# A change to a kernel

A Trainium2 kernel in raw Bass. Each change is traced through the code before it is run; then its result is given, and at the end why.

## The inputs

From the reference program:

~~~python
kernel_name = 'mk_seq_postln_d1_jaxref_r8_9aef4d'
~~~

The reference program's inputs, by name, type and shape:

~~~text
L0_attn_x: float32 [2, 2048, 128]
L0_attn_Wq: float32 [128, 512]
L0_attn_Wk: float32 [128, 512]
L0_attn_Wv: float32 [128, 128]
L0_attn_Wb: float32 [128, 4]
L0_attn_Wg: float32 [128, 128]
L0_attn_Wo: float32 [128, 128]
L0_attn_norm_w: float32 [32]
L0_ffn_gate_w: float32 [8, 128]
L0_ffn_w1: float32 [8, 128, 448]
L0_ffn_w2: float32 [8, 448, 128]
L0_ffn_w3: float32 [8, 128, 448]
~~~

## The kernel

This version passes the check below. Parts that the changes do not touch are left out, as marked.

~~~python
from contextlib import ExitStack
import numpy as np
import concourse.bass as bass
from concourse import mybir
F32 = mybir.dt.float32
F32R = mybir.dt.float32r
BF16 = mybir.dt.bfloat16
I32 = mybir.dt.int32
U32 = mybir.dt.uint32
ALU = mybir.AluOpType
ACT = mybir.ActivationFunctionType
AX = mybir.AxisListType
P = 128
B, S, D = 2, 2048, 128
H, DK, DV = 4, 128, 32
E, F, TOPK = 8, 448, 2
CAP = int(S * TOPK / E * 1.25)
FC, FT = F // P, F % P
HID = 2 * FC + 1
NT = B * S // P
NP = NT // B
U = B * H
ROWS = B * E * CAP
SPARE = 4 * P
CT = CAP // P
HALF = CAP // 2
# ... lines 27 to 33 stand in the diff
XW = D + E
XS_ZEROS = ROWS // P // 8
# ... lines 36 to 45 stand in the diff
PLACE = {f: i for i, f in enumerate(FILLS)}
def bank(kind, n, part=0):
    return PLACE[kind, n, part] % 3
def group_of(n):
    return n if n < 2 else n // 2 + 1
def chunks_in(q):
    return (q,) if q < 2 else (2 * q - 2, 2 * q - 1)
def rows_in(q):
    return slice(64 * q, 64 * q + 64) if q < 2 else slice(0, P)
def at_group(what, n):
    if 0 <= n < NP and n == chunks_in(group_of(n))[-1]:
        what(group_of(n))
def at(what, n, *rest):
    if 0 <= n < NP:
        what(n, *rest)
def wait(eng, sem, value):
    if isinstance(value, int) and value <= 0:
        return
    eng.wait_ge(sem, value)
# ... lines 65 to 98 left out
def flipped(k):
    return (XB, slice(0, YT * P), slice(0, YT * P)) if k == 0 else (REST, slice(256, 512), slice(YT * P, CAP))
def build(nc, x, xT, WkT, WqT, Wvb, Wg, Wo, norm_w, gateT, w13_in, w2, out):
    xs_d = nc.dram_tensor("slots_in", (ROWS + SPARE, W), F32, kind="Internal").ap()
    x1_d = nc.dram_tensor("x1_store", (NT * P + 2 * CAP, D), F32, kind="Internal").ap()
# ... lines 104 to 109 left out
    with ctx:
        def sb(name, shape, dt=F32):
            return ctx.enter_context(nc.sbuf_tensor(name, shape, dt))
        def sem(name):
            return ctx.enter_context(nc.semaphore(name))
        ps = ctx.enter_context(nc.psum_tensor("ps", [P, 8, 512], F32))
# ... lines 116 to 134 left out
        ids = sb("ids", [P, NP, B, TOPK])
# ... lines 136 to 149 left out
        xk = sb("xk", [P, B, NP, D])
        y = sb("y", [P, YR, B, H, P])
        gq = sb("gq", [P, 2, B, H, P])
        PT = sb("PT", [P, 2, U, P])
        V = sb("V", [P, VR, B, H * DV])
# ... lines 155 to 176 left out
        x32 = sb("x32", [P, U, 32])
        z64 = sb("z64", [P, U, 32])
        x64 = sb("x64", [P, H, 64])
        z128 = sb("z128", [P, H, 64])
        TT = sb("TT", [P, U, P])
# ... lines 182 to 204 left out
        idxf = sb("idxf", [P, 2, TOPK])
        oh = sb("oh", [P, 2, TOPK, E])
        M = sb("M", [P, 2, B, E], BF16)
        pr = sb("pr", [P, 2, TOPK, E])
        cnt = sb("cnt", [P, 4])
        sc = sb("sc", [P, 4])
        sl = sb("sl", [P, 4])
        sv = sb("sv", [P, 4])
        rs = sb("rs", [P, 2])
        wv = sb("wv", [P, 2, TOPK])
        slot = sb("slot", [P, 2, 4], U32)
        w13 = sb("w13", [P, 2, 2, F])
        w13h = sb("w13h", [P, 2, 2, F], F32R)
# ... lines 218 to 225 stand in the diff
                    for k in (0, 1))
        wgs = [w_[:, 2 * H * D:2 * H * D + H * DV] for w_ in wide]
        xhs, xls = (x_[:].rearrange("p a c -> p (a c)").rearrange("p (r b t) -> p r b t", r=XR, b=B)
                    for x_ in (xeTh, xeTl))
        hb = sb("hb", [P, 2, FC + 1, CAP])
        A = hb[:].rearrange("p a c t -> p (a c t)")[:, 0:AR * U * P].rearrange("p (r u t) -> p r u t", r=AR, u=U)
        filled_s = sb("filled_s", [P, CT])
        row_m = sb("row_m", [P, CT])
        row_k = sb("row_k", [P, CT])
        row_f = sb("row_f", [P, CT])
        row = sb("row", [P, 2, CT], U32)
        gs = sb("gs", [P, 2, CT])
        ye = xk[:, 1, 0:2 * CT].rearrange("p (a i) d -> p a i d", a=2)
# ... lines 239 to 267 left out
        emptied = {"y": (y_free, 2), "v": (v_out, 1), "kk": (a_out, 2), "gq": (gq_out, 2), "g": (g_out, 1),
                   "kq": (pt_out, 2)}
# ... lines 270 to 288 left out
        x32_out = sem("x32_out")
# ... lines 290 to 293 left out
        t64_out = sem("t64_out")
# ... lines 295 to 297 left out
        z128_out = sem("z128_out")
        w128_mm = sem("w128_mm")
        t128_out = sem("t128_out")
# ... lines 301 to 303 left out
        r_out = sem("r_out")
# ... lines 305 to 309 left out
        zs_out = sem("zs_out")
# ... lines 311 to 326 left out
        acc_read = sem("acc_read")
# ... lines 328 to 360 left out
        G1 = NP // LG
# ... lines 362 to 372 left out
        def _(sp):
# ... lines 374 to 386 left out
            def load_xk(k):
                some = slice(k * NP // XK_CHUNKS, (k + 1) * NP // XK_CHUNKS)
# ... lines 389 to 408 left out
            def send_blocks(n):
# ... lines 410 to 415 left out
                for k in range(4):
                    sp.dma_start(ad_d[k::4, 0:1024].rearrange("u (r c) -> r u c", c=32),
                                 A[32 * k:32 * k + 32, n % AR, :, 32 * k:32 * k + 32]).then_inc(a_st, 16)
# ... lines 419 to 434 left out
                sp.dma_start(w2s[:, we, 0:FC], w2[bass.ds(e, 1), 0:FC * P].rearrange("o (c p) d -> p (o c) d", p=P)
                             ).then_inc(w2_ld[we], 16)
                sp.dma_start(w2s[FT:P, we, FC], w2[bass.ds(e, 1), FC * P:F].rearrange("o p d -> p (o d)")
                             ).then_inc(w2_ld[we], 16)
            def store_x1(p):
                sp.wait_ge(x1_ready, p + 1)
                sp.dma_start(tile_of(x1_d[0:NT * P], p), x1[:, p % 2, :, 0, 0:D]).then_inc(x1_st[p % 2], 16)
            for p in range(NP + LAST):
                if p == 3:
                    send_inverse(0)
                at(load_blocks, p - 1)
                if p == 4:
                    send_inverse(1)
# ... lines 448 to 454 stand in the diff
                    load_xk((4, 7, 11, 15).index(p))
                at(send_blocks, p)
                if p == NP + 1:
                    load_weights(0, 0)
                    load_weights(1, 1)
            xs_n = xs_d[0:ROWS, :].rearrange("(n p i) d -> n p i d", p=P, i=CT)
            def load_slots(n, par):
                wait(sp, xeT_mm, n - 1)
                wait(sp, row_ready, n - 1)
                sp.dma_start(xe[:, par], xs_n[bass.ds(n, 1)].rearrange("o p i d -> p (o i) d")).then_inc(xe_ld[par], 16)
            sp.wait_ge(scat[0], 64 * (NP // 2))
            sp.wait_ge(scat[1], 64 * (NP // 2 - 1))
            for n in range(4):
# ... lines 468 to 504 left out
        def _(pe):
            mm = nc.tensor.matmul
# ... lines 507 to 513 left out
            def have_x(n):
                pe.wait_ge(xT_ld[n * XT_CHUNKS // NP], 16)
            def setup_keys():
                pe.wait_ge(wk_ld, 16)
                for h in range(H):
                    last = mm(ps[:, LV, D * h:D * h + D], wkT[:, h, :], wkT[:, h, :], start=True, stop=True)
                last.then_inc(setup_mm, 1)
            def setup_rest():
                pe.wait_ge(w_ld, 16 * (4 + H))
                for h in range(H):
                    last = mm(ps[:, ZA, D * h:D * h + D], wqT[:, h, :], wkT[:, h, :], start=True, stop=True)
                last.then_inc(setup_mm, 1)
                pe.wait_ge(consts_dve, 1)
                mm(ps[:, MB, 0:E], avg[:], gt[:], start=True, stop=True).then_inc(setup_mm, 1)
# ... lines 528 to 531 left out
                mm(ps[:, OB, 256:256 + E], woT[:], rx[:, D:XW], start=True, stop=True).then_inc(setup_mm, 1)
            def products(to, whole, parts, n):
                if n < XF:
                    return mm(to, whole, xTs[:, :, cols(n)], start=True, stop=True)
                hi, lo = parts
                r = n % XR
                mm(to, hi, xhs[:, r], start=True, stop=False)
                mm(to, hi, xls[:, r], start=False, stop=False)
                return mm(to, lo, xhs[:, r], start=False, stop=True)
            def keys(n, g):
                have_x(n)
                if n >= XF:
                    pe.wait_ge(xl_made, n - XF + 1)
# ... lines 545 to 550 left out
            def values(n):
                to = free_bank("v", n)
                for b in range(B):
                    last = mm(ps[:, to, VW * b:VW * b + VW], xTs[:, b, cols(n)], wvb[:], start=True, stop=True)
                last.then_inc(fill_mm, 1)
            def key_key(n, b):
                pe.wait_ge(y_free, 2 * n + 2)
                to = free_bank("kk", n, b)
                mm(ps[:, to, :], xTs[:, b, cols(n)], y[:, n % YR, b].rearrange("p h t -> p (h t)"),
                   start=True, stop=True).then_inc(fill_mm, 1)
            def queries(n, g):
                if n == 0:
                    pe.wait_ge(setup_act, 2)
                to = free_bank("gq", n, g)
                for k in range(2):
                    last = products(ps[:, to, 256 * k:256 * k + 256].rearrange("p (b t) -> p b t", b=B),
                                    Nq[:, 2 * g + k, :], [w_[:, 2 * g + k, :] for w_ in Nqs], n)
                last.then_inc(fill_mm, 1)
            def key_query(n, b):
                pe.wait_ge(gq_out, 2 * n + 2)
                to = free_bank("kq", n, b)
                mm(ps[:, to, :], xTs[:, b, cols(n)], gq[:, n % 2, b].rearrange("p h t -> p (h t)"),
                   start=True, stop=True).then_inc(fill_mm, 1)
            def gate_in(n):
                to = free_bank("g", n)
# ... lines 576 to 582 stand in the diff
                        s = slice(32 * k, 32 * k + 32)
                        last = mm(ps[s, LV, 16 * u:16 * u + 16], A[s, n % AR, u, s], xh[s, n % 2, u, :],
                                  start=True, stop=True)
                last.then_inc(z32_mm, 1)
            def w_32(n):
                pe.wait_ge(z32_out, n + 1)
                apart(pe)
                for u in range(U):
                    for k in range(4):
                        s = slice(32 * k, 32 * k + 32)
                        last = mm(ps[s, LV, 256 + 16 * u:256 + 16 * u + 16], xi[s, n % 2, u, :], z32[s, u, :],
                                  start=True, stop=True)
                last.then_inc(w32_mm, 1)
            def z_64(n):
                pe.wait_ge(x32_out, n + 1)
                apart(pe)
                for u in range(U):
                    for m in range(2):
                        s, t = slice(64 * m, 64 * m + 32), slice(64 * m + 32, 64 * m + 64)
                        last = mm(ps[s, LV, 32 * u:32 * u + 32], A[t, n % AR, u, s], x32T[t, n % 2, u, :],
                                  start=True, stop=True)
                last.then_inc(z64_mm, 1)
            def w_64(n):
                pe.wait_ge(z64_out, n + 1)
                apart(pe)
                for u in range(U):
                    for m in range(2):
                        s = slice(64 * m, 64 * m + 32)
                        last = mm(ps[s, LV, 256 + 32 * u:256 + 32 * u + 32], x32[s, u, :], z64[s, u, :],
                                  start=True, stop=True)
                last.then_inc(w64_mm, 1)
# ... lines 614 to 624 stand in the diff
                pe.wait_ge(z128_out, n + 1)
                pe.wait_ge(x64_act, n + 1)
                pe.wait_ge(x64_dve, n + 1)
                apart(pe)
# ... lines 629 to 635 stand in the diff
                if p:
                    pe.wait_ge(zs_out, p)
                    pe.wait_ge(d_out, p)
                else:
                    pe.wait_ge(consts_dve, 1)
                apart(pe)
                for b in range(B):
                    for h in range(H):
                        last = mm(ps[DV * h:DV * h + DV, CB, P * b:P * b + P], Zs[:, b, DV * h:DV * h + DV],
                                  y[:, p % YR, b, h, :], start=True, stop=True)
                last.then_inc(ks_mm, 1)
            def turn_keys(p):
                pe.wait_ge(ks_out, p + 1)
                for b in range(B):
                    last = nc.tensor.transpose(ps[:, CB, 256 + P * b:256 + P * b + P], KSt[:, b, :], ident[:])
                last.then_inc(tr1_mm, 1)
            def deltas(p):
                pe.wait_ge(r_out, p + 1)
                pe.wait_ge(t128_out, p + 1)
                apart(pe)
                for u in range(U):
                    b, h = u // H, u % H
                    last = mm(ps[DV * h:DV * h + DV, CB, P * b:P * b + P], R[:, u, :], TT[:, u, :],
                              start=True, stop=True)
                last.then_inc(dT_mm, 1)
            def turn_deltas(p):
                pe.wait_ge(dT_out, p + 1)
                for b in range(B):
                    last = nc.tensor.transpose(ps[:, CB, 256 + P * b:256 + P * b + P], dT[:, b, :], ident[:])
                last.then_inc(tr2_mm, 1)
            def state_queries(p):
                wait(pe, orms_out, p)
                apart(pe)
                for b in range(B):
                    for h in range(H):
                        mm(ps[DV * h:DV * h + DV, OB, P * b:P * b + P], Zs[:, b, DV * h:DV * h + DV],
                           gq[:, p % 2, b, h, :], start=(b == 0), stop=False, skip_group_check=True)
            def new_state(p):
# ... lines 674 to 680 stand in the diff
                    last = mm(ps[:, ZA, P * b:P * b + P], xk[:, b, p, :],
                              dl[:, H * b:H * b + H, :].rearrange("p h d -> p (h d)"),
                              start=(p == 0 and b == 0), stop=True, skip_group_check=True)
                last.then_inc(z_mm, 1)
            def outputs(p):
                pe.wait_ge(d_out, p + 1)
                pe.wait_ge(pt_out, 2 * p + 2)
                apart(pe)
                for u in range(U):
                    b, h = u // H, u % H
                    last = mm(ps[DV * h:DV * h + DV, OB, P * b:P * b + P], dl[:, u, :], PT[:, p % 2, u, :],
                              start=False, stop=True, skip_group_check=True)
                last.then_inc(o_mm, 1)
            def head_sums(p):
                pe.wait_ge(o_out, p + 1)
                mm(ps[:, OB, 256:512], heads[:], osq[:], start=True, stop=True).then_inc(sum_mm, 1)
            def project_x(p):
                if p:
                    pe.wait_ge(x1_ready, p)
                else:
                    pe.wait_ge(setup_dve, 4)
                for b in range(B):
                    mm(ps[:, MB, XW * b:XW * b + XW], xTs[:, b, cols(p)], rx[:], start=(b == 0), stop=False,
                       skip_group_check=True)
            def project(p):
                pe.wait_ge(og_out, p + 1)
                for b in range(B):
                    last = mm(ps[:, MB, XW * b:XW * b + XW], og[:, P * b:P * b + P], wox[:], start=False, stop=True,
                              skip_group_check=True)
                last.then_inc(proj_mm, 1)
            def count(p):
                if p:
# ... lines 713 to 719 stand in the diff
                for _ in range(n):
                    mm(ps[:, CB, 0:P], ident[:], ident[:], start=True, stop=True)
            setup_keys()
            pe.wait_ge(wv_ld, 16)
# ... lines 724 to 763 stand in the diff
                return nc.tensor.transpose(ps[:, at, to:to + P], xe[:, par, i, 0:D], ident[:])
            def flip_first():
                for k, tiles in enumerate((range(YT), range(YT, CT))):
                    pe.wait_ge(xe_first[k], 16)
                    for i in tiles:
                        last = turn_tile(0, i)
                    last.then_inc(xeT_mm if k else xeT_first, 1)
            def flip(n, par):
                pe.wait_ge(xe_ld[par], 8 * n + 8 * par)
                pe.wait_ge(xl_ready, 2 * n)
                wait(pe, ye_ready, CT * (n - 1))
                for i in range(CT):
                    last = turn_tile(par, i)
                last.then_inc(xeT_mm, 1)
            def hidden(n, e, we, par, first=False):
# ... lines 779 to 783 left out
                for s in range(8):
# ... lines 785 to 788 left out
                    for k, c in enumerate((c1, c3)):
# ... lines 790 to 798 left out
                        for t, (w_, x_) in enumerate(((wh, xeTh), (wh, xeTl), (wl, xeTh))):
                            last = mm(ps[:, HB[fill % 5], 0:HALF], w_[:, P * c:P * c + P], x_[:, par, cols],
                                      start=(t == 0), stop=(t == 2))
                    last.then_inc(h_mm, 1)
            def down(n, e, we, par, ahead=True):
# ... lines 804 to 806 left out
                for i in range(CT):
# ... lines 808 to 811 left out
                    for c in range(FC + 1):
                        last = mm(result_at(i), hb[:, par, c, P * i:P * i + P], w2s[:, we, c, :],
# ... lines 814 to 816 left out
            pe.wait_ge(slot_ready, NP)
# ... lines 818 to 835 left out
        def _(act):
            link = Link(act, link_act)
            af = nc.scalar.activation
# ... lines 839 to 842 left out
            def keys_out(n, g):
                src = filled("y", n, g)
                wait(act, ks_mm, n - YR + 1)
                af(y[:, n % YR, :, 2 * g:2 * g + 2, :].rearrange("p b h t -> p h b t"),
                   ps[:, src, :].rearrange("p (h b t) -> p h b t", h=2, b=B), ACT.Copy).then_inc(y_free, 1)
            def values_out(n):
# ... lines 849 to 851 left out
                af(eb[:, n % 2], both[:, :, H * DV:VW], ACT.Exp, scale=-1.0).then_inc(den_out, 1)
                wait(act, vk_out, n - VR + 1)
                af(V[:, n % VR], both[:, :, 0:H * DV], ACT.Copy).then_inc(v_out, 1)
            def key_key_out(n, b):
                src = filled("kk", n, b)
                wait(act, z128_mm, n - AR + 1)
                af(A[:, n % AR, H * b:H * b + H, :], ps[:, src, :].rearrange("p (h t) -> p h t", h=H),
                   ACT.Copy).then_inc(a_out, 1)
            def queries_out(n, g):
                src = filled("gq", n, g)
                wait(act, o_mm, n - 1)
                af(gq[:, n % 2, :, 2 * g:2 * g + 2, :].rearrange("p b h t -> p h b t"),
                   ps[:, src, :].rearrange("p (h b t) -> p h b t", h=2, b=B), ACT.Copy).then_inc(gq_out, 1)
            def gate_out(n):
                src = filled("g", n)
                wait(act, silu_out, n)
                af(G[:], ps[:, src, 0:2 * P], ACT.Copy)
                af(eg[:], ps[:, src, 0:2 * P], ACT.Exp, scale=-1.0).then_inc(g_out, 1)
            def gate_sigmoid(n):
                act.wait_ge(g_out, n + 1)
                link(af(lsg[:], eg[:], ACT.Ln, bias=one[:]))
                af(sg[:], lsg[:], ACT.Exp, scale=-1.0).then_inc(sg_out, 1)
            def key_norms(n):
                act.wait_ge(ss_ld, 16 * n + 16)
                wait(act, vk_out, n - 1)
                link(af(lns[:], ssd[:, n % 3], ACT.Ln, bias=tiny[:]))
                af(sq[:, n % 2], lns[:], ACT.Exp, scale=0.5).then_inc(sq_out, 1)
            def deltas_out(p):
                act.wait_ge(dT_mm, p + 1)
                af(dT[:], ps[:, CB, 0:256].rearrange("p (b t) -> p b t", b=B), ACT.Copy).then_inc(dT_out, 1)
            def deltas_turned(p):
                act.wait_ge(tr2_mm, p + 1)
                wait(act, o_mm, p)
                af(dl[:].rearrange("p u d -> p (u d)"), ps[:, CB, 256:512], ACT.Copy).then_inc(d_out, 1)
            def t_diag(n):
                act.wait_ge(x32_out, n + 1)
                wait(act, dT_mm, n)
                for k in range(4):
                    s = slice(32 * k, 32 * k + 32)
                    last = af(TT[s, :, 32 * k:32 * k + 32], x32T[s, n % 2], ACT.Copy)
                last.then_inc(tdiag_out, 1)
            def x64_diag(n):
                wait(act, w128_mm, n)
                for b in range(B):
                    for k in range(2):
                        s = slice(32 * k, 32 * k + 32)
                        last = af(x64[64 * b + 32 * k:64 * b + 32 * k + 32, :, 32 * k:32 * k + 32],
                                  x32[s, H * b:H * b + H, :], ACT.Copy)
                last.then_inc(x64_act, 1)
# ... lines 901 to 912 stand in the diff
                act.wait_ge(o_mm, p + 1)
                wait(act, og_out, p)
                af(osq[:], ps[:, OB, 0:2 * P], ACT.Square)
                af(o[:], ps[:, OB, 0:2 * P], ACT.Copy).then_inc(o_out, 1)
            def head_norms(p):
                act.wait_ge(sum_mm, p + 1)
                link(af(oln[:], ps[:, OB, 256:512], ACT.Ln, scale=1.0 / DV, bias=eps[:]))
                af(orms[:], oln[:], ACT.Exp, scale=-0.5).then_inc(orms_out, 1)
            def x1_rstd(p):
                act.wait_ge(ve_out, p + 1)
                link(af(vl[:], ve[:], ACT.Ln))
                af(rstd[:], vl[:], ACT.Exp, scale=-0.5).then_inc(rstd_out, 1)
            def softmax(p):
                act.wait_ge(nm_out, p + 1)
                for j in range(2):
                    last = af(e8[:, j, :], v8[:, j, :], ACT.Exp, scale=rstd[:, j:j + 1], bias=nm[:, j:j + 1],
                              accum_out=es[:, j:j + 1])
                last.then_inc(e8_out, 1)
            def w_high(e, we, k):
                act.wait_ge(ew_ld[we], 8 * e + 16 - 8 * we)
                wait(act, h_mm, 16 * (e - 1))
                af(w13h[:, we, k, :], w13[:, we, k, :], ACT.Copy).then_inc(wh_ready, 1)
            def clear(p, i):
                k = 6 * (p - 6) + i - 2
                if 0 <= k < XS_ZEROS:
                    act.dma_start(xs_d[k * 8 * P:(k + 1) * 8 * P, :].rearrange("(p r) d -> p (r d)", p=P),
                                  zeros[:]).then_inc(xs_zero, 16)
                if k == XS_ZEROS:
                    act.dma_start(xs_d[ROWS:ROWS + SPARE, :].rearrange("(p r) d -> p (r d)", p=P),
                                  zeros[:, 0:SPARE // P * W]).then_inc(xs_zero, 16)
            def x_high(n):
                act.wait_ge(xT_ld[n * XT_CHUNKS // NP], 16)
                if n >= XF + XR:
                    act.wait_ge(fill_mm, PLACE["gq", n - XR, 1] + 1)
                af(xhs[:, n % XR], xTs[:, :, cols(n)], ACT.Copy).then_inc(xh_made, 1)
            def weights_high():
                af(Mks[0], Mk[:], ACT.Copy)
                af(wgs[0], wg[:], ACT.Copy)
                af(Nqs[0], Nq[:], ACT.Copy).then_inc(split_act, 1)
# ... lines 952 to 997 stand in the diff
                    at, cols, to = flipped(k)
                    af(xeTh[:, 0, to], ps[:, at, cols], ACT.Copy).then_inc(xeT_ready, 1)
            def turn(n, par):
                act.wait_ge(xeT_mm, n + 1)
                wait(act, h_mm, 8 * (n - 1))
                for k in (1, 0):
                    at, cols, to = flipped(k)
                    af(xeTh[:, par, to], ps[:, at, cols], ACT.Copy).then_inc(xeT_ready, 1)
            def gate(n, s):
                act.wait_ge(h_mm, 8 * n + s + 1)
                wait(act, h_ready, 8 * n + s - 3)
                src, to = (slice(0, P), slice(0, P)) if s % 4 else (slice(0, FT), slice(FT, P))
                af(hs[to, s % 4, :], ps[src, HB[fill_of(s) % 5], 0:HALF], ACT.Silu).then_inc(hs_ready, 1)
            def y_out(n, par):
                wait(act, y_back[par], CT * (8 * n - 8 * par))
                act.wait_ge(row_ready, n + 1)
                for i in range(CT):
                    if i in (0, YT):
                        act.wait_ge(y_mm, 2 * n + 1 + i // YT)
                    af(ye[:, par, i, :], result_at(i), ACT.Identity,
# ... lines 1018 to 1038 left out
            def normal(g):
                act.wait_ge(scale_ready, place_of(g, BY_ACT))
                for t in range(SCALED[g]):
                    rows = rows_l[:, LG * g + t, :]
                    last = af(rows, rows, ACT.Identity, scale=rstd_l[:, g, t:t + 1], bias=off_l[:, g, t:t + 1])
                last.then_inc(last_ready, 1)
            def root(g):
                act.wait_ge(var_ready, g + 1)
                link(af(ln_l[:, g], ve_l[:, g], ACT.Ln))
                af(rstd_l[:, g], ln_l[:, g], ACT.Exp, scale=-0.5).then_inc(rstd_ready, 1)
# ... lines 1049 to 1056 left out
        def _(dve):
            link = Link(dve, link_dve)
            v = nc.vector
            for t in (TT, xi, Zs, x64):
# ... lines 1061 to 1072 left out
            for k in range(4):
                link(v.tensor_scalar(spare[:, k:k + 1], pcol[:], float(ROWS + P * k), None, ALU.add))
                link(v.tensor_scalar(shift[:, k:k + 1], spare[:, k:k + 1], -1.0, float(k // TOPK * CAP - 1),
# ... lines 1076 to 1090 left out
            def inverse_in(n):
# ... lines 1092 to 1097 left out
            def z32_copy(n):
                dve.wait_ge(z32_mm, n + 1)
                wait(dve, w32_mm, n)
                v.tensor_scalar(z32[:], ps[:, LV, 0:128].rearrange("p (u c) -> p u c", u=U), low[:], None,
                                ALU.mult).then_inc(z32_out, 1)
            def x32_copy(n):
                dve.wait_ge(w32_mm, n + 1)
                dve.wait_ge(xh_out, n + 1)
                link(v.tensor_tensor(x32T[:, n % 2, :, 16:32], xh[:, n % 2],
                                     ps[:, LV, 256:384].rearrange("p (u c) -> p u c", u=U), ALU.subtract))
                wait(dve, w64_mm, n)
                wait(dve, x64_act, n)
                v.transpose(x32[:].rearrange("p u c -> p (u c)"),
                            x32T[:, n % 2].rearrange("p u c -> p (u c)")).then_inc(x32_out, 1)
            def z64_copy(n):
                dve.wait_ge(z64_mm, n + 1)
                for m in range(2):
                    s = slice(64 * m, 64 * m + 32)
                    last = v.tensor_copy(z64[s], ps[s, LV, 0:256].rearrange("p (u c) -> p u c", u=U))
                last.then_inc(z64_out, 1)
            def t64_copy(n):
                dve.wait_ge(w64_mm, n + 1)
                wait(dve, dT_mm, n)
                for m in (1, 0):
                    s = slice(64 * m, 64 * m + 32)
                    last = v.tensor_scalar(TT[s, :, 64 * m + 32:64 * m + 64],
                                           ps[s, LV, 256:512].rearrange("p (u c) -> p u c", u=U), -1.0, None, ALU.mult)
                last.then_inc(t64_out, 1)
            def x64_turned(n):
                dve.wait_ge(t64_out, n + 1)
                wait(dve, w128_mm, n)
                for u in range(U):
                    b, h = u // H, u % H
                    last = v.transpose(x64[64 * b + 32:64 * b + 64, h, 0:32], TT[0:32, u, 32:64])
                last.then_inc(x64_dve, 1)
            def keys_read(p):
                dve.wait_ge(ks_mm, p + 1)
                v.tensor_copy(KSt[:], ps[:, CB, 0:256].rearrange("p (b t) -> p b t", b=B)).then_inc(ks_out, 1)
            def residues(p):
# ... lines 1137 to 1139 left out
                v.tensor_tensor(R[:], Vk[:, p % 2], ps[:, CB, 256:512].rearrange("p (u d) -> p u d", u=U),
                                ALU.subtract).then_inc(r_out, 1)
            def state_copy(p):
                dve.wait_ge(z_mm, p + 1)
                v.tensor_copy(Zs[:], ps[:, ZA, 0:256].rearrange("p (b c) -> p b c", b=B)).then_inc(zs_out, 1)
            def scale_blocks(q):
# ... lines 1146 to 1158 left out
            def solve_first():
                dve.wait_ge(c2_out, 1)
                r = rows_in(0)
                for j in range(15):
                    m = 15 - j
                    pr_ = prod[r, 0:m * (j + 1)].rearrange("p (i c) -> p i c", c=j + 1)
                    link(v.tensor_tensor(pr_, bc(a16[r, j + 1:, j], 2, j + 1), bc(xs[r, 0, j, 0:j + 1], 1, m), ALU.mult))
                    link(v.tensor_tensor(xs[r, 0, j + 1:, 0:j + 1], xs[r, 0, j + 1:, 0:j + 1], pr_, ALU.subtract))
                v.tensor_copy(xs[r, 1], xs[r, 0].rearrange("p r c -> p c r")).then_inc(solved_first, 1)
            def masked(n, b):
                dve.wait_ge(fill_mm, PLACE["kq", n, b] + 1)
                wait(dve, o_mm, n - 1)
                v.tensor_tensor(PT[:, n % 2, H * b:H * b + H, :],
                                ps[:, bank("kq", n, b), :].rearrange("p (h t) -> p h t", h=H),
                                bc(upper[:], 1, H), ALU.mult).then_inc(pt_out, 1)
            def gated_values(p):
# ... lines 1175 to 1177 left out
            def gated_out(p):
# ... lines 1179 to 1183 left out
            def normalise(p):
# ... lines 1185 to 1198 left out
            def experts(p):
# ... lines 1200 to 1208 left out
            def offsets(p):
# ... lines 1210 to 1212 left out
            def x1_out(p, which=range(2)):
# ... lines 1214 to 1223 left out
            def place(p):
                dve.wait_ge(cum_mm, p + 1)
                acc = ps[:, ZA, 256:256 + B * E].rearrange("p (j e) -> p j e", j=B)
                v.tensor_tensor(pr[:], oh[:], bc(acc, 2, TOPK), ALU.mult).then_inc(acc_read, 1)
                dve.wait_ge(acc_read, p + 1)
                link(v.tensor_reduce(cnt[:], pr[:].rearrange("p j k e -> p (j k) e"), AX.X, ALU.add))
                link(v.tensor_tensor(sc[:], cnt[:], shift[:], ALU.add))
                link(v.scalar_tensor_tensor(out=sl[:], in0=idxf[:].rearrange("p j k -> p (j k)"), scalar=float(B * CAP),
                                            in1=sc[:], op0=ALU.mult, op1=ALU.add))
                link(v.scalar_tensor_tensor(out=sv[:], in0=cnt[:], scalar=float(CAP), in1=sl[:], op0=ALU.is_le,
# ... lines 1234 to 1238 left out
                v.scalar_tensor_tensor(out=x1[:, p % 2, :, :, D + 1], in0=cnt[:].rearrange("p (j k) -> p j k", j=B),
                                       scalar=float(CAP), in1=wv[:], op0=ALU.is_le,
                                       op1=ALU.mult).then_inc(slot_ready, 1)
            def w_low(e, we, k):
                dve.wait_ge(wh_ready, 2 * e + k + 1)
                wait(dve, h_mm, 16 * (e - 1))
                v.tensor_tensor(w13l[:, we, k, :], w13[:, we, k, :], w13h[:, we, k, :].bitcast(F32),
                                ALU.subtract).then_inc(wl_ready, 1)
            def x_rest(n):
                dve.wait_ge(xh_made, n - XF + 1)
                if n >= XF + XR:
                    dve.wait_ge(fill_mm, PLACE["gq", n - XR, 1] + 1)
                v.tensor_tensor(xls[:, n % XR], xTs[:, :, cols(n)], xhs[:, n % XR].bitcast(F32),
                                ALU.subtract).then_inc(xl_made, 1)
            def weights_low():
                dve.wait_ge(split_act, 1)
                for parts, whole in ((Mks, Mk[:]), (wgs, wg[:]), (Nqs, Nq[:])):
                    last = v.tensor_tensor(parts[1], whole, parts[0].bitcast(F32), ALU.subtract)
# ... lines 1257 to 1296 stand in the diff
                    wait(dve, y_mm, 2 * (n - 1))
                c, c3, g = chunks_of(s)
                rows_ = slice(0, P) if c3 else slice(FT, P)
                at = HB[(fill_of(s) + (1 if c3 else 0)) % 5]
                v.tensor_tensor(hb[rows_, par, c, HALF * g:HALF * g + HALF], ps[rows_, at, 0:HALF], hs[rows_, s % 4, :],
                                ALU.mult).then_inc(h_ready, 1)
            def rows(n, par, first=False):
                if first:
                    for k in range(2):
                        dve.wait_ge(xe_first[k], 16)
                else:
                    dve.wait_ge(xe_ld[par], 8 * n + 8 * par)
                v.tensor_scalar(filled_s[:], xe[:, par, :, D], 0.0, None, ALU.is_gt)
# ... lines 1310 to 1316 left out
            def x_low(n, par, parts=(1, 0)):
                for i, k in enumerate(parts):
                    dve.wait_ge(xeT_ready, 2 * n + 1 + i)
                    at, turned, cols = flipped(k)
                    v.tensor_tensor(xeTl[:, par, cols], ps[:, at, turned], xeTh[:, par, cols].bitcast(F32),
                                    ALU.subtract).then_inc(xl_ready, 1)
            def unit(e, we, par, ahead=True, clear=False, first=False):
                n = 2 * e + par
                rows(n, par, first)
                for s in range(8):
                    gated(n, par, s)
                    if clear and s == 1:
                        v.memset(hb[0:FT, par, FC, :], 0.0)
                    if ahead and s == 5:
                        w_low(e + 1, 1 - we, par)
# ... lines 1332 to 1334 left out
            for e in range(2):
                for par in range(2):
                    unit(e, e, par, clear=e == 0, first=(e, par) == (0, 0))
# ... lines 1338 to 1378 left out
        def _(pool):
# ... lines 1380 to 1395 left out
            g.iota(ids[:], pattern=[[P, NP], [S, B], [0, TOPK]], base=1, channel_multiplier=1,
# ... lines 1397 to 1411 left out
            def scatter(p):
                last = p == NP - 1
# ... lines 1414 to 1427 left out
            def silu_of(n):
                pool.wait_ge(sg_out, n + 1)
                wait(pool, og_out, n - 1)
                g.tensor_tensor(silu[:, n % 2], G[:], sg[:], ALU.mult).then_inc(silu_out, 1)
            def scaled_values(n):
                pool.wait_ge(sq_out, n + 1)
                pool.wait_ge(v_out, n + 1)
                wait(pool, r_out, n - 1)
                g.tensor_tensor(Vk[:, n % 2], V[:, n % VR].rearrange("p j (h d) -> p (j h) d", h=H),
                                bc(sq[:, n % 2], 2, DV), ALU.mult).then_inc(vk_out, 1)
            for p in range(NP + LAST):
                if p == 1:
                    scaled_values(0)
                    pool.wait_ge(vk_out, 1)
                if p:
# ... lines 1443 to 1452 stand in the diff
                pool.wait_ge(row_ready, n + 1)
                wait(pool, y_back[par], CT * (8 * n - 8 * par))
                for i in range(CT):
                    pool.wait_ge(ye_ready, CT * n + i + 1)
                    apart(pool)
                    g.indirect_dma_start(out=x1_d[:, :], in_=ye[:, par, i, :], in_offset=None,
                                         out_offset=bass.IndirectOffsetOnAxis(ap=row[:, par, i:i + 1], axis=0),
                                         compute_op=ALU.add).then_inc(y_back[par], 16)
            for par in range(2):
                send_back(par, par)
            with pool.Fori(1, E) as i:
                for par in range(2):
                    send_back(2 * i + par, par)
# ... lines 1466 to 1496 left out
~~~

## The check

Each version is built for the chip and then run in the instruction-level simulator with its race detector on. The run must end, and the outputs must be finite and agree with the reference within bounds. A version can fail by a data race, a semaphore race, a deadlock, NaN or inf, wrong values, a read of memory that it has not written, or a refusal by the build. The simulator fills memory that was never written with NaN and refuses most reads of bytes that still belong to an earlier tile.

## Change 1, to the kernel above

~~~diff
--- before.py
+++ after.py
@@ -27,7 +27,7 @@
 W = D + 2
 EPS = 1e-5
 LG = 4
-XF, XR = 5, 5
+XF, XR = 5, 6
 SCALE = DK ** -0.5
 BLK = 16 * 32 + 16
 VW = H * DV + H
@@ -36,10 +36,10 @@
 XT_CHUNKS = 4
 XK_CHUNKS = 4
 LV, ZA, CB, OB, MB = 3, 4, 5, 6, 7
-STEP_FILLS = (("v", 1, 0), ("kk", 1, 0), ("kq", 5, 1), ("g", 4, 0), ("gq", 4, 0), ("gq", 4, 1), ("kk", 1, 1),
-              ("y", 0, 0), ("kq", 4, 0), ("y", 0, 1))
-LAST = 9
-YR, AR, VR = 4, 4, 4
+STEP_FILLS = (("v", 1, 0), ("kk", 1, 0), ("kk", 1, 1), ("kq", 6, 1), ("g", 5, 0), ("gq", 5, 0), ("gq", 5, 1),
+              ("y", 0, 0), ("y", 0, 1), ("kq", 5, 0))
+LAST = 10
+YR, AR, VR = 5, 5, 4
 def order_of_fills():
     return [(kind, p - back, part) for p in range(NP + LAST) for kind, back, part in STEP_FILLS if 0 <= p - back < NP]
 FILLS = order_of_fills()
@@ -218,8 +218,8 @@
         w13l = sb("w13l", [P, 2, 2, F], F32R)
         w2s = sb("w2s", [P, 2, FC + 1, D])
         xe = sb("xe", [P, 2, CT, W])
-        xeTh = sb("xeTh", [P, 2, CAP], F32R)
-        xeTl = sb("xeTl", [P, 2, CAP], F32R)
+        xeTh = sb("xeTh", [P, 2, XR * P], F32R)
+        xeTl = sb("xeTl", [P, 2, XR * P], F32R)
         hs = sb("hs", [P, 4, HALF])
         wide = [w_[:].rearrange("p a k f -> p (a k f)") for w_ in (w13h, w13l)]
         Mks, Nqs = ([w_[:, H * D * k:H * D * k + H * D].rearrange("p (h d) -> p h d", h=H) for w_ in wide]
@@ -448,7 +448,7 @@
                 if p > 4:
                     at_group(send_inverse, p - 2)
                 at(load_inverse, p - 3)
-                at(store_x1, p - 6)
+                at(store_x1, p - 7)
                 if p in (3, 5, 8):
                     load_xT(1 + (3, 5, 8).index(p))
                 if p in (4, 7, 11, 15):
@@ -576,7 +576,7 @@
                 products(ps[:, to, 0:2 * P].rearrange("p (b t) -> p b t", b=B), wg[:], wgs, n).then_inc(fill_mm, 1)
             def z_32(n):
                 pe.wait_ge(xh_out, n + 1)
-                wait(pe, t128_out, n)
+                wait(pe, t64_out, n)
                 apart(pe)
                 for u in range(U):
                     for k in range(4):
@@ -614,11 +614,12 @@
             def z_128(n):
                 pe.wait_ge(tdiag_out, n + 1)
                 pe.wait_ge(t64_out, n + 1)
+                pe.wait_ge(r_out, n + 1)
                 apart(pe)
                 for h in range(H):
                     for b in range(B):
                         u, s = H * b + h, slice(64 * b, 64 * b + 64)
-                        last = mm(ps[s, LV, 64 * h:64 * h + 64], A[64:128, n % AR, u, 0:64], TT[64:128, u, 64:128],
+                        last = mm(ps[s, CB, 64 * h:64 * h + 64], A[64:128, n % AR, u, 0:64], TT[64:128, u, 64:128],
                                   start=True, stop=True)
                 last.then_inc(z128_mm, 1)
             def w_128(n):
@@ -629,7 +630,7 @@
                 for h in range(H):
                     for b in range(B):
                         s = slice(64 * b, 64 * b + 64)
-                        last = mm(ps[s, LV, 256 + 64 * h:256 + 64 * h + 64], x64[s, h, :], z128[s, h, :],
+                        last = mm(ps[s, CB, 256 + 64 * h:256 + 64 * h + 64], x64[s, h, :], z128[s, h, :],
                                   start=True, stop=True)
                 last.then_inc(w128_mm, 1)
             def state_keys(p):
@@ -674,7 +675,7 @@
                 pe.wait_ge(xk_ld[p * XK_CHUNKS // NP], 16 * B)
                 pe.wait_ge(d_out, p + 1)
                 if p:
-                    pe.wait_ge(acc_read, p)
+                    wait(pe, acc_read, p - 1)
                 else:
                     pe.wait_ge(setup_act, 2)
                 for b in range(B):
@@ -713,7 +714,7 @@
                     mm(ps[:, ZA, 256:256 + B * E], rest[:], M[:, 1 - p % 2].rearrange("p b e -> p (b e)"),
                        start=False, stop=True, skip_group_check=True)
                 pe.wait_ge(M_out, p + 1)
-                pe.wait_ge(zs_out, p + 1)
+                pe.wait_ge(zs_out, min(p + 2, NP))
                 mm(ps[:, ZA, 256:256 + B * E], tri[:], M[:, p % 2].rearrange("p b e -> p (b e)"),
                    start=False, stop=True, skip_group_check=True).then_inc(cum_mm, 1)
             def keep_on(n):
@@ -724,40 +725,40 @@
             pe.wait_ge(setup_act, 1)
             for p in range(NP + LAST):
                 at(values, p - 1)
-                at(turn_keys, p - 5)
+                if p == 5:
+                    keep_on(22)
+                at(z_128, p - 6)
+                at(z_32, p - 5)
                 at(key_key, p - 1, 0)
-                at(z_128, p - 5)
-                at(project, p - 6)
-                if p == NP + 5:
-                    keep_on(9)
-                at(key_query, p - 5, 1)
-                at(w_128, p - 5)
-                at(gate_in, p - 4)
-                at(queries, p - 4, 0)
-                at(deltas, p - 5)
-                at(state_queries, p - 5)
-                at(queries, p - 4, 1)
-                at(turn_deltas, p - 5)
                 at(key_key, p - 1, 1)
                 if p == 1:
                     setup_rest()
-                at(count, p - 6)
-                if p == NP + 5:
+                at(w_128, p - 6)
+                at(w_32, p - 5)
+                at(project_x, p - 7)
+                at(project, p - 7)
+                if p == NP + 6:
+                    keep_on(9)
+                at(key_query, p - 6, 1)
+                at(gate_in, p - 5)
+                at(queries, p - 5, 0)
+                at(deltas, p - 6)
+                at(state_queries, p - 6)
+                at(z_64, p - 5)
+                at(turn_deltas, p - 6)
+                at(queries, p - 5, 1)
+                at(new_state, p - 6)
+                at(outputs, p - 6)
+                at(state_keys, p - 5)
+                at(w_64, p - 5)
+                at(keys, p, 0)
+                at(turn_keys, p - 5)
+                at(count, p - 7)
+                if p == NP + 6:
                     keep_on(36)
-                if p == 4:
-                    keep_on(22)
-                at(z_32, p - 4)
-                at(outputs, p - 5)
-                at(project_x, p - 5)
-                at(keys, p, 0)
-                at(w_32, p - 4)
-                at(new_state, p - 5)
-                at(key_query, p - 4, 0)
-                at(z_64, p - 4)
-                at(state_keys, p - 4)
-                at(head_sums, p - 5)
                 at(keys, p, 1)
-                at(w_64, p - 4)
+                at(head_sums, p - 6)
+                at(key_query, p - 5, 0)
             def turn_tile(par, i):
                 at, cols, _ = flipped(i // YT)
                 to = cols.start + P * (i % YT)
@@ -901,12 +902,12 @@
             def z128_copy(n):
                 act.wait_ge(z128_mm, n + 1)
                 wait(act, w128_mm, n)
-                af(z128[:], ps[:, LV, 0:256].rearrange("p (h c) -> p h c", h=H), ACT.Copy).then_inc(z128_out, 1)
+                af(z128[:], ps[:, CB, 0:256].rearrange("p (h c) -> p h c", h=H), ACT.Copy).then_inc(z128_out, 1)
             def t128_copy(n):
                 act.wait_ge(w128_mm, n + 1)
                 for b in range(B):
                     last = af(TT[0:64, H * b:H * b + H, 64:128],
-                              ps[64 * b:64 * b + 64, LV, 256:512].rearrange("p (h c) -> p h c", h=H), ACT.Copy,
+                              ps[64 * b:64 * b + 64, CB, 256:512].rearrange("p (h c) -> p h c", h=H), ACT.Copy,
                               scale=-1.0)
                 last.then_inc(t128_out, 1)
             def outputs_out(p):
@@ -952,46 +953,49 @@
             act.wait_ge(setup_mm, 1)
             af(Mk[:].rearrange("p h d -> p (h d)"), ps[:, LV, :], ACT.Copy).then_inc(setup_act, 1)
             for p in range(NP + LAST):
-                at(key_key_out, p - 3, 0)
-                at(z128_copy, p - 7)
-                at(t128_copy, p - 7)
-                at(x1_rstd, p - 8)
-                at(queries_out, p - 6, 0)
-                at(deltas_out, p - 7)
-                at(gate_out, p - 6)
-                at(deltas_turned, p - 7)
-                at(key_key_out, p - 3, 1)
-                if p == 3:
+                at(values_out, p - 1)
+                at(z128_copy, p - 6)
+                if p - 8 < NP - 1:
+                    at(softmax, p - 8)
+                if p >= XF:
+                    at(x_high, p)
+                clear(p, 0)
+                at(key_key_out, p - 1, 0)
+                clear(p, 1)
+                at(key_key_out, p - 1, 1)
+                if p == 1:
                     act.wait_ge(consts_dve, 1)
                     act.wait_ge(setup_mm, 2)
                     af(Nq[:].rearrange("p h d -> p (h d)"), ps[:, ZA, :], ACT.Copy, scale=SCALE).then_inc(setup_act, 1)
                     act.wait_ge(consts_pool, 1)
-                at(softmax, p - 8)
-                at(gate_sigmoid, p - 6)
-                at(key_norms, p - 5)
-                clear(p, 0)
-                at(queries_out, p - 6, 1)
-                if p == 6:
+                at(t128_copy, p - 6)
+                at(x64_diag, p - 5)
+                clear(p, 2)
+                at(gate_out, p - 5)
+                at(queries_out, p - 5, 0)
+                at(deltas_out, p - 6)
+                at(x1_rstd, p - 7)
+                if p - 7 == NP - 1:
+                    softmax(NP - 1)
+                at(deltas_turned, p - 6)
+                if p == 4:
                     act.wait_ge(setup_act, 2)
                     weights_high()
-                clear(p, 1)
-                at(outputs_out, p - 7)
-                at(t_diag, p - 6)
-                clear(p, 2)
-                if p - 7 == NP - 1:
+                clear(p, 3)
+                at(queries_out, p - 5, 1)
+                at(gate_sigmoid, p - 5)
+                at(outputs_out, p - 6)
+                clear(p, 4)
+                if p - 6 == NP - 1:
                     w_high(0, 0, 0)
-                at(keys_out, p - 2, 0)
-                at(head_norms, p - 7)
-                if p - 7 == NP - 1:
+                at(key_norms, p - 3)
+                at(t_diag, p - 5)
+                at(keys_out, p, 0)
+                at(keys_out, p, 1)
+                clear(p, 5)
+                at(head_norms, p - 6)
+                if p - 6 == NP - 1:
                     w_high(0, 0, 1)
-                clear(p, 3)
-                at(keys_out, p - 2, 1)
-                at(x64_diag, p - 6)
-                clear(p, 4)
-                at(values_out, p - 2)
-                if p > XF:
-                    at(x_high, p - 1)
-                clear(p, 5)
             def turn_first():
                 for k in (0, 1):
                     act.wait_ge(xeT_mm if k else xeT_first, 1)
@@ -1257,40 +1261,41 @@
                 last.then_inc(split_dve, 1)
             prepare()
             for p in range(NP + LAST):
+                at(masked, p - 6, 0)
+                at(z32_copy, p - 5)
+                at(x64_turned, p - 6)
+                if p - 8 < NP - 1:
+                    at(place, p - 8)
                 at(x32_copy, p - 5)
-                at(state_copy, p - 6)
-                at(masked, p - 5, 0)
-                at(z64_copy, p - 5)
-                at(keys_read, p - 5)
-                at(gated_values, p - 6)
-                at(t64_copy, p - 5)
-                if p - 6 == NP - 1:
-                    w_low(0, 0, 0)
-                at(gated_out, p - 6)
-                if p - 6 == NP - 1:
-                    w_low(0, 0, 1)
-                at(x64_turned, p - 5)
-                at(residues, p - 5)
+                at_group(scale_blocks, p - 2)
+                if p == 2:
+                    solve_first()
                 if p == XF:
                     weights_low()
                 if p >= XF:
                     at(x_rest, p)
-                at_group(scale_blocks, p - 2)
-                if p == 2:
-                    solve_first()
-                at(normalise, p - 6)
-                at(masked, p - 5, 1)
-                at(experts, p - 6)
-                at(inverse_in, p - 4)
-                at(offsets, p - 6)
-                if p - 6 == NP - 1:
+                at(normalise, p - 7)
+                at(masked, p - 6, 1)
+                at(experts, p - 7)
+                at(z64_copy, p - 5)
+                at(state_copy, p - 6)
+                at(offsets, p - 7)
+                if p - 7 == NP - 1:
                     x1_out(NP - 1, (0,))
                     place(NP - 1)
                     x1_out(NP - 1, (1,))
                     continue
-                at(x1_out, p - 6)
-                at(z32_copy, p - 4)
-                at(place, p - 6)
+                at(x1_out, p - 7)
+                at(keys_read, p - 5)
+                at(t64_copy, p - 5)
+                at(residues, p - 5)
+                at(gated_values, p - 6)
+                if p - 6 == NP - 1:
+                    w_low(0, 0, 0)
+                at(inverse_in, p - 4)
+                at(gated_out, p - 6)
+                if p - 6 == NP - 1:
+                    w_low(0, 0, 1)
             def gated(n, par, s):
                 dve.wait_ge(hs_ready, 8 * n + s + 1)
                 if s == 0:
@@ -1443,10 +1448,10 @@
                     at_group(solve, p)
                 if p == 1:
                     pool.wait_ge(solved, 1)
-                if p > 1:
-                    at(scaled_values, p - 1)
-                at(silu_of, p - 2)
-                at(scatter, p - 4)
+                if p > 2:
+                    at(scaled_values, p - 2)
+                at(silu_of, p - 3)
+                at(scatter, p - 6)
             for k in range(2):
                 pool.wait_ge(x1_st[k], 16 * (NP // 2))
             def send_back(n, par):
~~~

### Trace

**Step 1, the hunks in order.**
- Constants: XR 5→6, fill order rewritten, LAST 9→10, YR and AR 4→5. Touches y, A, xhs/xls and the three rotating fill banks.
- xeTh/xeTl widen from CAP=640 to XR*P=768.
- store_x1 one step later.
- z_32 waits t64_out n instead of t128_out n.
- z_128 and w_128 move from bank LV to CB; z_128 also waits r_out.
- new_state waits acc_read p-1; count waits zs_out min(p+2, NP).
- PE loop reordered.
- z128_copy and t128_copy read CB.
- ACT loop reordered, now without the two-step lag.
- DVE loop reordered.
- Pool: scaled_values p-2, silu_of p-3, scatter p-6.

**Step 2, shapes.** CAP = 2048*2/8*1.25 = 640. hb holds 2*4*640 = 5120 elements a partition; A needs AR*U*P = 5*8*128 = 5120, an exact fit. xhs needs XR*B*P = 1536 = 2*768. y grows 4 KiB and xeTh/xeTl 1 KiB each; the total cannot be formed from the printed lines. flipped() slices only up to CAP, so the wider xeTh is legal.

**Step 3, fill order.** The PE emits per step values(p-1), key_key(p-1,0), key_key(p-1,1), key_query(p-6,1), gate_in(p-5), queries(p-5,0), queries(p-5,1), keys(p,0), keys(p,1), key_query(p-5,0). STEP_FILLS lists exactly that, so PLACE agrees with the fill count.

**Step 4, ring depths.** x_high(11) waits PLACE["gq",5,1]+1, filled at PE step 10: reachable. key_key_out(n=p-1) waits z128_mm n-4 = p-5, raised by z_128(p-6) in step p, before key_key. keys_out(p) waits ks_mm p-4, raised by state_keys(p-5) in step p, before keys(p,0). All three rings turn.

**Step 5, bank CB.** Can z_128(n) overwrite unread data? Its `pe.wait_ge(r_out, n + 1)` follows residues(n), which read CB 256:512, and keys_read(n) came before turn_keys(n). w_128 waits z128_out, so the ACT read of 0:256 is finished. deltas waits t128_out, turn_deltas waits dT_out, and state_keys(p) waits d_out p. Each engine switch on CB has a wait. keep_on at p=5 precedes state_keys(0), and at p=NP+6 follows outputs(NP-1), which waited d_out. No collision shows here.

**Step 6, banks LV and ZA.** z_32(n) waits t64_out n, the last DVE read of LV for n-1, and LV no longer holds the 128 stage. In ZA, new_state(n) waits acc_read n-1, meaning place(n-2) has read; count(n-1) comes later on the PE and waits zs_out n+1, meaning state_copy(n) has read. The last trip gives min(17,16)=16, reachable.

**Step 7, deadlock at a middle step p.** z_128(p-6) needs tdiag, t64 and r from step p-1. w_128(p-6) needs z128_out, placed early on ACT, and x64_turned(p-6), which DVE reaches after masked and z32_copy. project(p-7) needs gated_out of step p-1. state_keys(p-5) needs state_copy(p-6), which follows z64_copy(p-5), and z_64 is issued before state_keys. head_norms(p-6) stands at the end of ACT's step and releases gated_out(p-6). No cycle is found among the printed lines.

**Step 8, the ACT reordering: who orders x64_diag?** The function reads x32:
`wait(act, w128_mm, n)` … `af(x64[...], x32[s, H * b:H * b + H, :], ACT.Copy)`.
It has no wait for x32_out. The writer is DVE's x32_copy(n): `v.transpose(x32[:]..., x32T...).then_inc(x32_out, 1)`.

Before the change ACT ran `at(t_diag, p - 6)` ahead of `at(x64_diag, p - 6)`, and t_diag opens with `act.wait_ge(x32_out, n + 1)`. That wait covered the following x64_diag(n).

After the change the step holds `at(t128_copy, p - 6)`, `at(x64_diag, p - 5)`, `clear`, `at(gate_out, p - 5)` … `at(key_norms, p - 3)`, `at(t_diag, p - 5)`. So x64_diag(n) now runs before t_diag(n). The latest x32_out wait ACT has passed is t_diag(n-1), for value n.

**Step 9, does an indirect wait cover it?** First trip, p=5, n=0. `wait(act, w128_mm, 0)` returns at once, and t128_copy(-1) is skipped. ACT's last wait is key_key_out(4,1), satisfied by the PE's key_key(4,1). On the PE, w_32(0) comes after key_key(4,1), and x32_copy(0) waits `w32_mm, n + 1`. So nothing ACT has passed follows the write of x32. x32_copy(0) itself has `wait(dve, x64_act, 0)`, also empty. Read and write of x32 are unordered both ways.

Middle trip, p=10, n=5. x64_diag(5) waits w128_mm 5, and t128_copy(4) waited the same value, raised by w_128(4). On the PE w_128(4) precedes w_32(5), and x32_copy(5) still needs w_32(5). x32_copy(5) waits x64_act 5, which is x64_diag(4), not x64_diag(5). Again unordered. gate_out and queries_out, whose fills follow w_32, come only after x64_diag.

The Trainium skill's overview page states that the engines run independently and synchronise only through semaphores, so list position gives no help.

**Step 10, which way it tips.** At n=0 the write needs w_32(0) and then two DVE operations, while ACT needs only to drain key_key(4,1). The read probably comes first and meets bytes no printed line has written; later trips would take the previous chunk's x32. Stale or NaN values follow from the same missing order. w_128 does wait x64_act n+1, but that count no longer implies good contents.

**Step 11, remaining places.** x64_turned waits t64_out n+1. t_diag and t64_copy wait dT_mm n before writing TT. x32_copy's own wait on x64_act n still guards the previous chunk's x64_diag reads. w_high at p=22-1 follows outputs_out(15), whose o_mm wait puts it after the last queries. Pool's later scaled_values only waits on earlier ACT work.

**Step 12, weighing.** Space, fills, CB and ZA close on printed waits. One fault remains: x64_diag(n) on ACT reads x32 with nothing ordering it after x32_copy(n) on DVE, on every schedule from n=0 on. The forecast is a data race on x32, first met at step 5; a report of unwritten memory or NaN on that same read is the second possibility.

Verdict before the run: it fails with a data race (chance of passing: 4 in 100).

### Result

The version read memory that it had not written, or went out of bounds.

~~~text
RuntimeError: Attempt to read data for sbuf tensor x32 (id: 67) accessed memory that's uninitialized
~~~

## Trying a fix

Steps 8 to 10 found it. The message's `x32` (id: 67) is the input of `x64_diag`, now placed before `t_diag`, whose `x32_out` wait had covered it. The repair supplies that wait inside `x64_diag`, so the new ACT order stays.

~~~diff
--- before.py
+++ after.py
@@ -893,4 +893,5 @@
                 last.then_inc(tdiag_out, 1)
             def x64_diag(n):
+                act.wait_ge(x32_out, n + 1)
                 wait(act, w128_mm, n)
                 for b in range(B):
~~~

The count `n + 1` is raised by the transpose that writes all of `x32`. The wait could close a cycle, but `x32_copy(p-5)` needs `w_32(p-5)`, which follows `w_128(p-6)`, and that needs only ACT work placed before `x64_diag(p-5)`. The next write of `x32` already waits for `x64_act`. What remains is a second fault hidden in left-out lines, such as the softmax buffers or SBUF space. Chance of passing: 84 in 100.

The patched version failed with a data race.

~~~text
PsumBankConflict: PSUM bank conflict (core 0): DVE READ(ps) and the earlier PE WRITE(ps) both use PSUM bank 4, partitions 0-31, and nothing orders them: the earlier instruction is PE instruction #2974 and engine DVE is only synchronized with PE instructions through #2965. Two engines may not access one 2048-byte PSUM bank within the same 32-partition quadrant at the same time, reads included and whether or not their bytes overlap (here partitions 0-127 on PE and 0-127 on DVE): the bank is one single-ported RAM per partition and the hardware does not arbitrate. On trn2 the NEFF runs to completion and NRT reports TRAINIUM_NC_ERROR_TYPE_PSUM_COLLISION (NRT_EXEC_COMPLETED_WITH_ERR, code 1004), a colliding read can return corrupted data and a colliding Activation or DVE write is mostly dropped; measured for every pairing of a PE write, an Activation read or write and a DVE read or write in one block, clean across quadrants and across banks. Order the two with a semaphore wait, or put them on different banks. (neuron-cc's scheduler fences such pairs, in a pass concourse does not run; Tile 
~~~

### A second try, on top of the first

The `x32` fault is gone, and a race that it hid now shows. Bank 4 is `ZA`. In `count(p)` the `rest` product writes it before the `zs_out` wait two lines below. Usually `state_keys(p-5)` waits for the needed `zs_out` first, but at step 21 it is skipped. If only instructions that write are numbered, #2965 is the last product of `new_state(15)`, eight of `outputs(15)` follow, and #2974 is `count(14)`'s `rest`, against the read in `state_copy(15)`. The change put `new_state` before `count`. The cut message names no tensor range. The `zs_out` wait must stand first. The same slip follows at step 22: `new_state(16)` is skipped, so nothing orders `count(15)`'s `rest` after `place(14)`'s read. An `acc_read` wait for `p` supplies that.

~~~diff
--- before.py
+++ after.py
@@ -711,9 +711,10 @@
                 last.then_inc(proj_mm, 1)
             def count(p):
+                pe.wait_ge(zs_out, min(p + 2, NP))
                 if p:
+                    pe.wait_ge(acc_read, p)
                     mm(ps[:, ZA, 256:256 + B * E], rest[:], M[:, 1 - p % 2].rearrange("p b e -> p (b e)"),
                        start=False, stop=True, skip_group_check=True)
                 pe.wait_ge(M_out, p + 1)
-                pe.wait_ge(zs_out, min(p + 2, NP))
                 mm(ps[:, ZA, 256:256 + B * E], tri[:], M[:, p % 2].rearrange("p b e -> p (b e)"),
                    start=False, stop=True, skip_group_check=True).then_inc(cum_mm, 1)
~~~

Both reads of `ZA` now precede the `rest` product. Moving `zs_out` adds no dependency to `count` as a whole. The `acc_read` count `p` comes from the first product of `place(p-1)`, before which that function waits only for the previous `count`, and DVE runs `place(p-1)` before the `experts(p)` that most likely raises `M_out`. That leaves deadlock unlikely. The remaining risk is a further drain-step race, or wrong values, in left-out lines. Chance of passing: 85 in 100.

The patched version passed the check.

The patched version passed, so both faults are cured in the simulator; it was not run on a chip. The `acc_read` wait was not tested alone. `count`'s `rest` product may no longer overlap the reads of `ZA`. The first race could also be mended by calling `t_diag` before `x64_diag`, at the cost of part of the new order. The first forecast's "needs only ACT work" is false: `w_128` also waits for `x64_dve`, which DVE raises. That forecast also looked for a second fault in left-out lines; the one that the run reported stands in printed code.

## Why change 1 failed

Engines are ordered only by semaphores, as the Trainium skill's overview page states. The printed code decides the first fault: before the change, `t_diag` opened with the `x32_out` wait and ACT issued it ahead of `x64_diag`. A chip could be harmed too, since nothing there orders the read either: it could take old bytes at n = 0, and the previous chunk's `x32` later (not run).

The second fault rests on the rule of the Trainium skill's PSUM page: a PE write and a DVE read of one bank and quadrant have to be ordered, whichever bytes they touch. A wait orders only what stands after it on its engine. Before the change `count(p-6)` stood ahead of `new_state(p-5)`. The preceding step's `state_keys(p-5)`, or `project(NP-1)` through `og_out` in the last `count`, had already followed the needed `state_copy`. `new_state(p)` then waited for `acc_read` p. On a chip such a collision raises an error and can corrupt the read.

The trace in hindsight. Steps 8 to 10 reached the real cause of the first failure; step 12 went wrong in ranking. Step 10 had already written that the read "probably comes first and meets bytes no printed line has written", yet step 12 put a race report above it. It assumed without checking that the missing order would be reported before the unwritten bytes. The check's text says that unwritten memory is NaN-filled and that its read is a failure, and the empty waits at n = 0 pointed to that outcome.

Step 6 is false at the end of the loop. It relied on the `zs_out` wait in `count`, which stands after the `rest` matmul. For most chunks `state_keys(n+1)` has already waited for `zs_out` n+1 on the PE. At p = NP+5 there is no such call, and the second run reported a conflict in that bank.

It also let `new_state(n)` cover `place(n-2)`, which holds only while n < NP. No such call stands ahead of `count(NP-1)`, and no printed wait ordered its `rest` matmul after the read in `place(NP-2)`. The patched version orders that pair too, though no run tested the gap by itself.

Step 12's claim that space and `ZA` close on printed waits is therefore unsupported: `ZA` had these gaps, and step 2 could not total the space. The last sentence of step 11 is false too: `scaled_values` also has `wait(pool, r_out, n - 1)`, which DVE raises.

To carry over. When a reordering moves a function ahead of a neighbour on the same engine, list the waits that each of the two had from the other and the accesses on other engines that each must now follow, and trace the first trip and the last trips, where neighbours are skipped. If its buffer's only writer has not run, expect for most reads, as for this activation's, an unwritten read before a race report.
